# A change to a kernel

A Trainium2 kernel in raw Bass. Each change is traced through the code before it is run; then its result is given, and at the end why.

## The inputs

From the reference program:

~~~python
kernel_name = 'mk_gnn_preln_d2_gnn_r8_71c7cb'
~~~

The reference program's inputs, by name, type and shape:

~~~text
x: float32 [1024, 512]
src: int32 [16384]
dst: int32 [16384]
L0_gnn_Wq: float32 [512, 512]
L0_gnn_bq: float32 [512]
L0_gnn_Wk: float32 [512, 512]
L0_gnn_bk: float32 [512]
L0_gnn_Wv: float32 [512, 512]
L0_gnn_bv: float32 [512]
L1_gnn_W1: float32 [512, 512]
L1_gnn_b1: float32 [512]
L1_gnn_gamma: float32 [512]
L1_gnn_beta: float32 [512]
L1_gnn_W2: float32 [512, 512]
L1_gnn_b2: float32 [512]
~~~

## The kernel

This version passes the check below. Parts that the changes do not touch are left out, as marked.

~~~python
from contextlib import ExitStack
import concourse.bass as bass
from concourse import mybir
P = 128
N = 1024
D = 512
E = 16384
NT = N // P
KC = D // P
NCH = E // P
HALF = 512
WIN = 64
NW = N // WIN
UNROLL = 4
RING = 4
ORDER = (14, 15) + tuple(range(14))
ITEM_BANKS = 4
LOADS = 2
XT = 4
EXACT = 4096.0
SCALE = float(D) ** -0.5
NEG = -1.0e6
EPS = 1e-5
ALU = mybir.AluOpType
ACT = mybir.ActivationFunctionType
AX = mybir.AxisListType
F32 = mybir.dt.float32
F32R = mybir.dt.float32r
BF16 = mybir.dt.bfloat16
F16 = mybir.dt.float16
I32 = mybir.dt.int32
I16 = mybir.dt.int16
U8 = mybir.dt.uint8
def gnn_kernel(nc, x, src, dst, Wq, bq, Wk, bk, Wv, bv, W1, b1, gamma, beta, W2, b2, out):
    ctx = ExitStack()
    def sb(name, shape, dt, where=ctx):
        return where.enter_context(nc.sbuf_tensor(name, shape, dt))
    def shared(*groups):
        made = []
        for g in groups:
            s = ExitStack()
            made += [sb(name, shape, dt, s) for name, shape, dt in g]
            s.close()
        return made
    def hold(name, kib):
        sb(name, [P, 256 * kib], F32)
    hT, pT, w2, _, w2_raw, g32 = shared(
        [("hT", [P, 2, KC, N], F32R)],
        [("pT", [P, 2, 2, NT, P], F32R), ("w2", [P, 2, KC, D], F32R)],
        [("pT_place", [P, 2, 2, NT, P], F32R), ("w2_raw", [P, 2, KC, D], F32)],
        [("g32", [P, KC, N], F32)])
    hold("region_hT", 32)
    wA, wA_raw, x1 = shared([("wA", [P, 2, KC, D], F32R)],
                            [("wA_raw", [P, 2, KC, D], F32)],
                            [("x1", [P, NT, D], F32)])
    hold("region_wA", 16)
    wB, wB_raw = shared([("wB", [P, 2, KC, D], F32R)], [("wB_raw", [P, 2, KC, D], F32)])
    hold("region_wB", 16)
    qh, _, src_oh, edge_i, edge_f, chunk1, hit, reach = shared(
        [("qh", [P, NT, 2, KC * P], F32R)],
        [("qh_first_half", [P, NT // 2, 2, KC * P], F32R), ("src_oh", [P, RING, UNROLL, HALF], BF16)],
        [("edge_i", [P, 2, P], I32), ("edge_f", [P, 2, P], F32), ("chunk1", [P, 2, NCH], F32),
         ("hit", [P, 2, NCH], F32), ("reach", [P, 2, NCH], F32)])
    hold("region_qh", 32)
    kT, cnt = shared([("kT", [P, 2, KC, N], F32R)], [("cnt", [P, NT, N], F32R)])
    hold("region_kT", 32)
    v, zT = shared([("v", [P, NT, 2, D], F32R)], [("zT", [P, 2, KC, N], F32R)])
    hold("region_v", 32)
    T = sb("T", [P, 2, N], F32)
    cnt16 = sb("cnt16", [P, NT, N], I16)
    adj = sb("adj", [P, NT, N], U8)
    xt = sb("xt", [P, XT, D], F32)
    ht, iota = shared([("ht", [P, D], F32)], [("iota", [P, HALF], F16)])
    hold("region_ht", 2)
    vb, iota_w, dcol, drel = shared([("vb", [P, 2, D], F32)],
                                    [("iota_w", [P, 2 * WIN, UNROLL], F16), ("dcol", [P, NCH + UNROLL], F16),
                                     ("drel", [P, 3, NCH + UNROLL], F16)])
    hold("region_vb", 4)
    dst_oh = sb("dst_oh", [P, RING, P, UNROLL], BF16)
    ecol = sb("ecol", [P, NCH + UNROLL], F32)
    hnT, res, res_h, adjT = shared(
        [("hnT", [P, 2, KC * P], F32R)],
        [("res", [P, HALF], F32R), ("res_h", [P, 2, P], F32R)],
        [("adjT", [P, 2, N], BF16)])
    hold("region_hnT", 4)
    bias_row = sb("bias_row", [P, 2, D], F32)
    ident = sb("ident", [P, P], F32)
    identb = sb("identb", [P, P], BF16)
    zerob = sb("zerob", [P, P], BF16)
    half_pow = sb("half_pow", [P, NT], F32)
    bcol = sb("bcol", [P, 4, KC], F32)
    win0 = sb("win0", [P, 2], F32)
    ext = sb("ext", [P, 2], F32)
    lim = sb("lim", [P, 5], F32)
    lohi = sb("lohi", [1, NW], I32)
    bnst1 = sb("bnst1", [P, NT, 6], F32)
    bnag1 = sb("bnag1", [P, NT, 2], F32)
# ... lines 98 to 107 left out
    bnc = sb("bnc", [P, 4, KC], F32)
    ps = ctx.enter_context(nc.psum_tensor("ps", [P, 8, HALF], F32))
    bank = lambda b: ps[:, b, :]
    sem_names = """
    ident_zeroed ident_ready zeros_ready pad_ready iota_ready tables_ready consts
    dst_in src_in ext_ready ext_ps edge_f_ready ecol_ps ecol_ready drel_ready lim_ready lim_ps bounds_ready
    x_in0 x_in1 x_in2 x_in3 bk_in bcol_in bias_in b1_in
    wA_in0 wA_in1 wB_in0 wB_in1 w2_in0 w2_in1 w00_hi w_hi w_lo wp_lo
    bn1_ready ln_coef h_ready item_ps item_hi item_lo hT_half_used
    onehots onehots_used c_done c16 adjT_ready loops_added adj_ps adj_evac
    deg_ready degm_ready degm_ps flag_ready dinv_ready
    s_ps mask_set masked top_ready exp_done rinv_ready pT_ps p_hi p_lo pv_ps xb_ready x1_ready
    bn_ready ln2_coef h2_ready h2T_ps h2T_hi h2T_lo w1_ps h1_tmp h1_hi h1_lo
    cnt_act cnt_dve bc_ps bc_ready agg1_ps g_ready g_stats z_coef z_ready z_hi z_lo
    w2_ps h2b_tmp h2b_hi h2b_lo agg2_ps out_ready out_done0 out_done1 out_done2 out_done3
    res_ready res_used pool_step dve_step
    """.split()
    S = {n: ctx.enter_context(nc.semaphore(n)) for n in sem_names}
    first_items = [("h", t, 0) for t in range(KC)]
    first_keys = [("k", 0, c) for c in range(KC)]
    ahead = [first_keys, [],
             [("v", 0, 0), ("h", 4, 0)], [("v", 1, 0), ("h", 5, 0)], [("v", 2, 0), ("h", 6, 0)], [("v", 3, 0), ("h", 7, 0)],
             [("v", 4, 0)], [("k", 1, 0), ("k", 1, 1)], [("k", 1, 2), ("k", 1, 3)], [("v", 5, 0)], [("v", 6, 0)],
             [("v", 7, 0)], [("q", 0, 0)], [("q", 0, 1)], [("q", 0, 2)], [("q", 0, 3)]]
    items = first_items + sum(ahead, []) + [("q", 1, c) for c in range(KC)]
    nth = lambda item: items.index(item) + 1
    item_bank = lambda item: 2 + item[2] if item in first_keys else 4 + items.index(item) % ITEM_BANKS
    adj_bank = lambda i: 2 + i % 2
    block_of = lambda i: ORDER[2 * i] // 2
    def item_dest(item, part):
        what, n, c = item
        if what == "h":
            return hT[:, part, :, n * P:(n + 1) * P]
        if what == "k":
            return kT[:, part, c, n * HALF:(n + 1) * HALF]
        if what == "q":
            return qh[:, 4 * n:4 * n + 4, part, c * P:(c + 1) * P]
        return v[:, n, part, :]
    def item_ps(item):
        ps_ = bank(item_bank(item))
        if item[0] == "h":
            return ps_.rearrange("p (k n) -> p k n", k=KC)
        return ps_.rearrange("p (t n) -> p t n", t=4) if item[0] == "q" else ps_
    weights = [(Wk, wA, wA_raw, "wA_in", 16), (Wv, wB, wB_raw, "wB_in", 16), (Wq, wA, wA_raw, "wA_in", 32),
               (W1, wB, wB_raw, "wB_in", 32), (W2, w2, w2_raw, "w2_in", 16)]
    w_hi_count = lambda i, j: i * LOADS + j
    def weight_load(i, j, what):
        k = KC // LOADS
        w, raw = weights[i][1:3]
        at, part = {"hi": (w, 0), "lo": (w, 1), "raw": (raw, 1)}[what]
        return at[:, part, j * k:(j + 1) * k, :]
    ACT_COUNTS, DVE_COUNTS = (0, 1, 2, 3), (4, 5, 6, 7)
    block = ctx.enter_context(nc.Block())
    @block.sync
    def _(sp):
        sp.dma_start(edge_i[:, 0, :], dst.rearrange("(c j) -> c j", j=P)).then_inc(S["dst_in"], 16)
        sp.dma_start(edge_i[:, 1, :], src.rearrange("(c j) -> c j", j=P)).then_inc(S["src_in"], 16)
        def load_x(n):
            if XT <= n < NT + XT:
                sp.wait_ge(S["h_ready"], n - XT + 1)
            if n >= NT + XT:
                sp.wait_ge(S["x1_ready"], n - NT - XT + 1)
            sp.dma_start(xt[:, n % XT, :], x[(n % NT) * P:(n % NT + 1) * P, :]).then_inc(S[f"x_in{n % XT}"], 16)
        def load_w(i):
            k = KC // LOADS
            for j in range(LOADS):
                sp.dma_start(weight_load(i, j, "raw"), weights[i][0].rearrange("(k p) n -> p k n", p=P)[
                    :, j * k:(j + 1) * k, :]).then_inc(S[f"{weights[i][3]}{j}"], 16)
        for t in range(XT):
            load_x(t)
        load_w(0)
        sp.dma_start(bcol[:, 1, :], bk.rearrange("(c p) -> p c", p=P),
                     allow_slow_non_contiguous=True).then_inc(S["bk_in"], 16)
        load_w(1)
        for i, b in ((0, bq), (2, gamma), (3, beta)):
            sp.dma_start(bcol[:, i, :], b.rearrange("(c p) -> p c", p=P),
                         allow_slow_non_contiguous=True).then_inc(S["bcol_in"], 16)
        for t in range(XT, NT):
            load_x(t)
        sp.dma_start(bias_row[:, 0, :], bv.rearrange("(o n) -> o n", o=1).to_broadcast([P, D])).then_inc(S["bias_in"], 16)
        sp.dma_start(bias_row[:, 1, :], b1.rearrange("(o n) -> o n", o=1).to_broadcast([P, D])).then_inc(S["b1_in"], 16)
        for t in range(XT):
            load_x(NT + t)
        sp.wait_ge(S["item_ps"], nth(("k", 1, KC - 1)))
        load_w(2)
        sp.wait_ge(S["item_ps"], nth(("v", NT - 1, 0)))
        load_w(3)
        sp.wait_ge(S["item_ps"], len(items))
        load_w(4)
        for t in range(XT, NT):
            load_x(NT + t)
        sp.wait_ge(S["xb_ready"], NT)
        sp.dma_start(bias_row[:, 0, :], b2.rearrange("(o n) -> o n", o=1).to_broadcast([P, D])).then_inc(S["bias_in"], 16)
        for t in range(NT):
            sp.wait_ge(S["out_ready"], t + 1)
            sp.dma_start(out[t * P:(t + 1) * P, :], xt[:, t % XT, :]).then_inc(S[f"out_done{t % XT}"], 16)
        for u in range(XT):
            sp.wait_ge(S[f"out_done{u}"], 16 * NT // XT)
    @block.gpsimd
    def _(pool):
        def pw(out_, in_, w):
            return pool.tensor_tensor(out_, in_, half_pow[:, 0:w], ALU.pow)
        pool.memset(ident[:, :], 0.0).then_inc(S["ident_zeroed"], 1)
        pool.iota(iota_w[:, :, :].rearrange("p (a d) u -> p a d u", a=2), pattern=[[N, 2], [1, WIN], [0, UNROLL]], base=0,
                  channel_multiplier=0, allow_small_or_imprecise_dtypes=True)
        pool.iota(win0[:, 0:1], pattern=[[0, 1]], base=0, channel_multiplier=WIN,
                  allow_small_or_imprecise_dtypes=True)
        pool.iota(win0[:, 1:2], pattern=[[0, 1]], base=WIN - 1, channel_multiplier=WIN,
                  allow_small_or_imprecise_dtypes=True)
        pool.iota(chunk1[:, 0, :], pattern=[[1, NCH]], base=1, channel_multiplier=0,
# ... lines 218 to 222 left out
        pool.affine_select(out=ident[:, :], in_=ident[:, :], compare_op=ALU.not_equal, fill=1.0, base=0,
                           pattern=[[-1, P]], channel_multiplier=1).then_inc(S["ident_ready"], 1)
        pool.iota(iota[:, :], pattern=[[1, HALF]], base=0, channel_multiplier=0,
                  allow_small_or_imprecise_dtypes=True).then_inc(S["iota_ready"], 1)
        pool.memset(half_pow[:, :], -0.5)
        pool.wait_ge(S["ident_ready"], 1)
        pool.tensor_copy(identb[:, :], ident[:, :]).then_inc(S["consts"], 1)
        n_steps = [0]
        def step(ins):
            n_steps[0] += 1
            ins.then_inc(S["pool_step"], 1)
            pool.wait_ge(S["pool_step"], n_steps[0])
        def ln1(t):
            p = slice(t, t + 2)
            pool.wait_ge(S["bn1_ready"], t + 2)
            pool.tensor_scalar(lnc[:, 0, p], bnag1[:, p, 0], -1.0, 0.0, ALU.mult, ALU.add)
            step(pool.tensor_scalar(lnc[:, 1, p], bnag1[:, p, 1], 1.0, EPS, ALU.mult, ALU.add))
            step(pw(lnc[:, 2, p], lnc[:, 1, p], 2))
            pool.tensor_tensor(lnc[:, 3, p], lnc[:, 0, p], lnc[:, 2, p], ALU.mult).then_inc(S["ln_coef"], 2)
        def split_w(i, loads=range(LOADS)):
            for j in loads:
                pool.wait_ge(S["w_hi"], w_hi_count(i, j))
                pool.tensor_tensor(weight_load(i, j, "lo"), weight_load(i, j, "raw"), weight_load(i, j, "hi").bitcast(F32),
                                   ALU.subtract).then_inc(S["wp_lo"], 1)
# ... lines 247 to 250 left out
        def add_bv(t):
            n = NT + t
            if t == 0:
                pool.wait_ge(S["bias_in"], 16)
            pool.wait_ge(S[f"x_in{n % XT}"], 16 * (n // XT + 1))
            pool.tensor_tensor(xt[:, n % XT, :], xt[:, n % XT, :], bias_row[:, 0, :], ALU.add).then_inc(S["xb_ready"], 1)
        def mask_fill(t):
            if t >= 2:
                pool.wait_ge(S["pT_ps"], t - 1)
            pool.memset(T[:, t % 2, :], NEG / SCALE).then_inc(S["mask_set"], 1)
        def ln2_coef(t):
            pool.wait_ge(S["bn_ready"], t + 1)
            step(pool.tensor_scalar(lnb[:, 0, t:t + 1], bnag[:, t, 1:2], 1.0, EPS, ALU.mult, ALU.add))
            step(pw(lnb[:, 1, t:t + 1], lnb[:, 0, t:t + 1], 1))
            pool.tensor_scalar(lnb[:, 2, t:t + 1], bnag[:, t, 0:1], lnb[:, 1, t:t + 1], -1.0, ALU.mult,
                               ALU.mult).then_inc(S["ln2_coef"], 1)
# ... lines 267 to 290 left out
    def _(act):
        def split_w(i, loads=range(LOADS)):
            for j in loads:
                act.wait_ge(S[f"{weights[i][3]}{j}"], weights[i][4])
                act.activation(weight_load(i, j, "hi"), weight_load(i, j, "raw"),
                               ACT.Copy).then_inc(S["w_hi"], 1)
        def layer_norm(t):
            act.wait_ge(S["ln_coef"], t + 1)
            if t >= KC:
                act.wait_ge(S["item_ps"], nth(("h", t - KC, 0)))
            act.activation(T[:, (t % KC) // 2, (t % 2) * D:(t % 2 + 1) * D], xt[:, t % XT, :], ACT.Relu,
                           bias=lnc[:, 3, t:t + 1], scale=lnc[:, 2, t:t + 1]).then_inc(S["h_ready"], 1)
        def counts(i):
            w = ORDER[i]
            rows = slice(w % 2 * WIN, (w % 2 + 1) * WIN)
            act.wait_ge(S["c_done"], i + 1)
            for a in range(2):
                act.activation(cnt16[rows, w // 2, a * HALF:(a + 1) * HALF], ps[a * WIN:(a + 1) * WIN, i % 2, :], ACT.Copy,
                               accum_out=degp[rows, a, w // 2:w // 2 + 1]).then_inc(S["c16"], 1)
        def adj_out(i):
            act.wait_ge(S["adj_ps"], i + 1)
            act.activation(adj[:, :, block_of(i) * P:(block_of(i) + 1) * P],
                           bank(adj_bank(i)).bitcast(BF16).rearrange("p (s n) -> p s n", s=NT),
                           ACT.Copy).then_inc(S["adj_evac"], 1)
        def hi_of(item):
            what, n, c = item
            act.wait_ge(S["item_ps"], nth(item))
            if what in "kq":
                if item == ("q", 1, 0):
                    act.wait_ge(S["c_done"], NW)
                act.activation(item_dest(item, 0), item_ps(item), ACT.Identity,
                               bias=bcol[:, "qk".index(what), c:c + 1]).then_inc(S["item_hi"], 1)
            else:
                act.activation(item_dest(item, 0), item_ps(item), ACT.Copy).then_inc(S["item_hi"], 1)
        for t in range(KC):
            layer_norm(t)
# ... lines 327 to 331 left out
        for i in range(NW):
            if i == 0:
                counts(i)
            for item in ahead[i]:
                hi_of(item)
            if i > 0:
                counts(i)
            if i < 2:
                layer_norm(KC + 2 * i)
                layer_norm(KC + 2 * i + 1)
            if i >= 4 and i % 2 == 0:
                adj_out(i // 2 - 2)
            if i == 10:
                split_w(2)
                act.wait_ge(S["bcol_in"], 48)
        adj_out(NT - 2)
        adj_out(NT - 1)
        hi_of(("q", 1, 0))
        def softmax_exp(t):
            act.wait_ge(S["top_ready"], t + 1)
            act.activation(T[:, t % 2, :], T[:, t % 2, :], ACT.Exp, bias=smx[:, 1, t:t + 1], scale=SCALE,
                           accum_out=smx[:, 2, t:t + 1]).then_inc(S["exp_done"], 1)
        def p_hi(t):
            act.wait_ge(S["pT_ps"], t + 1)
            if t >= 2:
                act.wait_ge(S["pv_ps"], t - 1)
            act.activation(pT[:, t % 2, 0, :, :], ps[:, 4:6, :].rearrange("p a (k n) -> p (a k) n", n=P),
                           ACT.Copy).then_inc(S["p_hi"], 1)
        def h2_relu(t):
            act.wait_ge(S["ln2_coef"], t + 1)
            if t >= 1:
                act.wait_ge(S["h2T_ps"], t)
            act.activation(ht[:, :], x1[:, t, :], ACT.Relu, bias=lnb[:, 2, t:t + 1],
                           scale=lnb[:, 1, t:t + 1]).then_inc(S["h2_ready"], 1)
        def h2T_hi(t):
            act.wait_ge(S["h2T_ps"], t + 1)
            if t >= 1:
                act.wait_ge(S["w1_ps"], t)
            act.activation(hnT[:, 0, :], bank(7), ACT.Copy).then_inc(S["h2T_hi"], 1)
        def h1_hi(t):
            act.wait_ge(S["h1_tmp"], t + 1)
            act.activation(qh[:, t, 0, :], vb[:, t % 2, :], ACT.Copy, scale=dinv[:, t:t + 1]).then_inc(S["h1_hi"], 1)
        def count_parts(blocks):
            for b in blocks:
                act.activation(cnt[:, b, :], cnt16[:, b, :], ACT.Copy).then_inc(S["cnt_act"], 1)
        act.wait_ge(S["dinv_ready"], 1)
        for i in range(NT + 2):
            if i >= 2:
                h2_relu(i - 2)
                h2T_hi(i - 2)
            if i == 1:
                hi_of(("q", 1, 2))
                act.wait_ge(S["hT_half_used"], 1)
            if 1 <= i <= NT:
# ... lines 386 to 394 left out
            if i == NT + 1:
                act.wait_ge(S["bc_ps"], 1)
                act.activation(T[:, 1, :], ps[:, 4:6, :].rearrange("p a n -> p (a n)"),
                               ACT.Copy).then_inc(S["bc_ready"], 1)
            if i >= 2:
                h1_hi(i - 2)
            if 0 <= i - 3 < LOADS:
                split_w(4, (i - 3,))
            if i == NT - 1:
                act.wait_ge(S["s_ps"], NT)
                act.wait_ge(S["loops_added"], NT)
                count_parts(ACT_COUNTS)
        for c in range(KC):
# ... lines 408 to 410 left out
            act.wait_ge(S["z_ready"], c + 1)
            act.activation(zT[:, 0, c, :], g32[:, c, :], ACT.Copy).then_inc(S["z_hi"], 1)
        for t in range(NT):
            act.wait_ge(S["h2b_tmp"], t + 1)
            act.activation(qh[:, t, 0, :], vb[:, t % 2, :], ACT.Copy, scale=dinv[:, t:t + 1]).then_inc(S["h2b_hi"], 1)
    @block.vector
    def _(dve):
        n_steps = [0]
        def step(ins):
            n_steps[0] += 1
            ins.then_inc(S["dve_step"], 1)
            dve.wait_ge(S["dve_step"], n_steps[0])
# ... lines 423 to 427 left out
        dve.wait_ge(S["src_in"], 16)
        step(dve.tensor_scalar(edge_f[:, 1, :], edge_i[:, 1, :], float(HALF), float(N), ALU.is_ge, ALU.mult))
        step(dve.tensor_tensor(edge_f[:, 0, :], edge_f[:, 1, :], edge_i[:, 0, :], ALU.add))
        dve.scalar_tensor_tensor(out=edge_f[:, 1, :], in0=edge_f[:, 1, :], scalar=-0.5, in1=edge_i[:, 1, :], op0=ALU.mult,
                                 op1=ALU.add).then_inc(S["edge_f_ready"], 1)
        def stats(t):
            for u in (t, t + 1):
                dve.wait_ge(S[f"x_in{u % XT}"], 16 * (u // XT + 1))
                ins = dve.bn_stats(bnst1[:, u, :], xt[:, u % XT, :])
            step(ins)
            for u in (t, t + 1):
                dve.bn_aggr(bnag1[:, u, :], bnst1[:, u:u + 1, :]).then_inc(S["bn1_ready"], 1)
# ... lines 440 to 443 left out
        low, high = (bank(1)[:, a * P:(a + 1) * P] for a in range(2))
        step(dve.tensor_scalar(hit[:, 0, :], low, win0[:, 1:2], None, ALU.is_le))
        step(dve.scalar_tensor_tensor(out=hit[:, 1, :], in0=high, scalar=win0[:, 0:1], in1=hit[:, 0, :], op0=ALU.is_ge,
                                      op1=ALU.mult))
# ... lines 448 to 454 left out
        dve.wait_ge(S["ecol_ps"], 1)
        dve.tensor_copy(dcol[:, 0:NCH], bank(3)[:, 0:NCH]).then_inc(S["ecol_ready"], 1)
        dve.tensor_copy(ecol[:, 0:NCH], bank(3)[:, P:P + NCH]).then_inc(S["ecol_ready"], 1)
        dve.wait_ge(S["wA_in0"], 16)
        dve.tensor_copy(weight_load(0, 0, "hi"), weight_load(0, 0, "raw")).then_inc(S["w00_hi"], 1)
        dve.wait_ge(S["lim_ps"], 1)
        dve.tensor_scalar(lohi[0:1, :], bank(0)[0:1, 0:NW], float(NCH), None, ALU.add).then_inc(S["bounds_ready"], 1)
        dve.wait_ge(S["bounds_ready"], 1)
        dve.wait_ge(S["ecol_ready"], 2)
        def adj_cols(i):
            dve.wait_ge(S["c16"], 4 * (i + 1))
            if i >= 2:
                dve.wait_ge(S["adj_ps"], i - 1)
            b = block_of(i)
            dve.tensor_scalar(adjT[:, i % 2, :], cnt16[:, b, :], 1.0, None, ALU.min).then_inc(S["adjT_ready"], 1)
            dve.wait_ge(S["adjT_ready"], i + 1)
            dve.tensor_tensor(cnt16[:, b, b * P:(b + 1) * P], cnt16[:, b, b * P:(b + 1) * P], identb[:, :],
                              ALU.add).then_inc(S["loops_added"], 1)
        def split_w(i, j):
            if (i, j) == (0, 0):
                dve.wait_ge(S["w00_hi"], 1)
            else:
                dve.wait_ge(S["w_hi"], w_hi_count(i, j))
            dve.tensor_tensor(weight_load(i, j, "lo"), weight_load(i, j, "raw"),
                              weight_load(i, j, "hi").bitcast(F32), ALU.subtract).then_inc(S["w_lo"], 1)
        def lo_of(item):
            what, n, c = item
            dve.wait_ge(S["item_hi"], nth(item))
            hi = item_dest(item, 0).bitcast(F32)
            if what in "kq":
                dve.scalar_tensor_tensor(out=item_dest(item, 1), in0=item_ps(item),
                                         scalar=bcol[:, "qk".index(what), c:c + 1], in1=hi, op0=ALU.add,
                                         op1=ALU.subtract).then_inc(S["item_lo"], 1)
            else:
                dve.tensor_tensor(item_dest(item, 1), item_ps(item), hi, ALU.subtract).then_inc(S["item_lo"], 1)
# ... lines 490 to 494 left out
        def targets_of(i):
            if i >= 1:
                dve.wait_ge(S["drel_ready"], i)
            dve.tensor_scalar(drel[:, i % 3, :], dcol[:, :], float(-WIN * ORDER[i]), None,
                              ALU.add).then_inc(S["drel_ready"], 1)
        def bounds_of(i):
            return dve.value_load(lohi[0:1, ORDER[i]:ORDER[i] + 1], min_val=256, max_val=257 * NCH)
        def onehots(i, bounds):
            first, end = bounds & 255, bounds >> 8
            dve.wait_ge(S["drel_ready"], i + 1)
            with dve.Fori(first, end, UNROLL) as c:
                k = dve.snap(made, min_val=0, max_val=NW * NCH // UNROLL)
                slot = k & (RING - 1)
                dve.wait_ge(S["onehots_used"], k + 1)
                for j in range(UNROLL):
                    dve.tensor_scalar(src_oh[:, bass.ds(slot, 1), j, :].rearrange("p a n -> p (a n)"), iota[:, :],
                                      ecol[:, bass.ds(c + j, 1)], None, ALU.is_equal)
                dve.tensor_tensor(dst_oh[:, bass.ds(slot, 1), :, :].rearrange("p a n u -> p (a n) u"), iota_w[:, :, :],
                                  drel[:, i % 3, bass.ds(c, UNROLL)].rearrange("p (o u) -> p o u", o=1).to_broadcast(
                                      [P, P, UNROLL]), ALU.is_equal).then_inc(S["onehots"], 1)
                dve.reg_add(made, made, 1)
        targets_of(0)
# ... lines 517 to 522 left out
        for i in range(NW):
# ... lines 524 to 527 left out
                for item in ahead[i - 2]:
                    lo_of(item)
            now = bounds
            if i + 1 < NW:
                targets_of(i + 1)
                bounds = bounds_of(i + 1)
            onehots(i, now)
            if i < 2:
                stats(KC + 2 * i)
            if i >= 3 and i % 2 == 1:
                adj_cols((i - 3) // 2)
            if i == 11:
                split_w(2, 0)
                split_w(2, 1)
                dve.wait_ge(S["bcol_in"], 48)
        for i in range(NW - 2, NW):
            for item in ahead[i]:
                lo_of(item)
        adj_cols(NT - 1)
        step(dve.scalar_tensor_tensor(out=deg[:, :], in0=degp[:, 0, :], scalar=1.0, in1=degp[:, 1, :], op0=ALU.add,
                                      op1=ALU.add))
        dve.tensor_reduce(degm[:, 0:1], deg[:, :], AX.X, ALU.max).then_inc(S["degm_ready"], 1)
        dve.sem_inc(S["deg_ready"], 1)
        lo_of(("q", 1, 0))
        def large_flag():
            dve.wait_ge(S["degm_ps"], 1)
            step(dve.tensor_reduce(degm[0:1, 1:2], bank(6)[0:1, 0:P], AX.X, ALU.max))
            step(dve.tensor_scalar(degm[0:1, 2:3], degm[0:1, 1:2], EXACT, None, ALU.is_gt))
            dve.tensor_copy(flag[0:1, 0:1], degm[0:1, 2:3]).then_inc(S["flag_ready"], 1)
        def mask_and_max(t):
            dve.wait_ge(S["mask_set"], t + 1)
            dve.wait_ge(S["s_ps"], t + 1)
            dve.copy_predicated(T[:, t % 2, :], adj[:, t, :],
                                ps[:, 2 * (t % 2):2 * (t % 2) + 2, :].rearrange("p a n -> p (a n)")
                                ).then_inc(S["masked"], 1)
            dve.wait_ge(S["masked"], t + 1)
            step(dve.tensor_reduce(smx[:, 0, t:t + 1], T[:, t % 2, :], AX.X, ALU.max))
            dve.tensor_scalar(smx[:, 1, t:t + 1], smx[:, 0, t:t + 1], -SCALE, None, ALU.mult).then_inc(S["top_ready"], 1)
        def p_lo(t):
            dve.wait_ge(S["p_hi"], t + 1)
            dve.tensor_tensor(pT[:, t % 2, 1, :, :], ps[:, 4:6, :].rearrange("p a (k n) -> p (a k) n", n=P),
                              pT[:, t % 2, 0, :, :].bitcast(F32), ALU.subtract).then_inc(S["p_lo"], 1)
            dve.wait_ge(S["exp_done"], t + 1)
            dve.reciprocal(smx[:, 3, t:t + 1], smx[:, 2, t:t + 1]).then_inc(S["rinv_ready"], 1)
        def residual(t):
            n = NT + t
            dve.wait_ge(S["xb_ready"], t + 1)
            dve.wait_ge(S["rinv_ready"], t + 1)
            dve.wait_ge(S["pv_ps"], t + 1)
            dve.scalar_tensor_tensor(out=x1[:, t, :], in0=bank(6), scalar=smx[:, 3, t:t + 1], in1=xt[:, n % XT, :],
                                     op0=ALU.mult, op1=ALU.add).then_inc(S["x1_ready"], 1)
            dve.wait_ge(S["x1_ready"], t + 1)
            step(dve.bn_stats(bnst[:, 0, :], x1[:, t, :]))
            dve.bn_aggr(bnag[:, t, :], bnst[:, 0:1, :]).then_inc(S["bn_ready"], 1)
            dve.wait_ge(S["bn_ready"], t + 1)
        def h2T_lo(t):
            dve.wait_ge(S["h2T_hi"], t + 1)
            dve.tensor_tensor(hnT[:, 1, :], bank(7), hnT[:, 0, :].bitcast(F32), ALU.subtract).then_inc(S["h2T_lo"], 1)
        def h1_out(t):
            dve.wait_ge(S["w1_ps"], t + 1)
            dve.tensor_tensor(vb[:, t % 2, :], bank(7), bias_row[:, 1, :], ALU.add).then_inc(S["h1_tmp"], 1)
            dve.wait_ge(S["h1_hi"], t + 1)
            dve.scalar_tensor_tensor(out=qh[:, t, 1, :], in0=vb[:, t % 2, :], scalar=dinv[:, t:t + 1],
                                     in1=qh[:, t, 0, :].bitcast(F32), op0=ALU.mult,
                                     op1=ALU.subtract).then_inc(S["h1_lo"], 1)
        dve.wait_ge(S["b1_in"], 16)
        for i in range(NT + 2):
# ... lines 595 to 598 left out
            if 1 <= i <= NT:
                p_lo(i - 1)
            if i == 1:
                lo_of(("q", 1, 3))
            if i == 0:
                lo_of(("q", 1, 1))
                large_flag()
            if i < NT:
                mask_and_max(i)
            if i >= 2:
                h1_out(i - 2)
            if i == NT - 1:
                dve.wait_ge(S["loops_added"], NT)
                for b in DVE_COUNTS:
                    dve.tensor_copy(cnt[:, b, :], cnt16[:, b, :]).then_inc(S["cnt_dve"], 1)
            if 1 <= i <= NT:
                residual(i - 1)
        def z_lo(c):
            dve.wait_ge(S["z_hi"], c + 1)
            dve.tensor_tensor(zT[:, 1, c, :], g32[:, c, :], zT[:, 0, c, :].bitcast(F32),
                              ALU.subtract).then_inc(S["z_lo"], 1)
        dve.wait_ge(S["flag_ready"], 1)
        large = dve.value_load(flag[0:1, 0:1], min_val=0, max_val=1)
        def rest_of_counts(g, cols, h_cols=None):
            with dve.If(large > 0):
                with dve.Fori(0, NT) as d:
                    dve.wait_ge(S["res_used"], d + g * NT + 1)
                    w = cols.stop - cols.start
                    if h_cols:
                        dve.tensor_copy(res_h[:, :, :], qh[:, bass.ds(d, 1), :, h_cols].rearrange(
                            "p t a n -> p (t a) n").bitcast(F32))
                    dve.tensor_tensor(res[:, 0:w], cnt16[:, bass.ds(d, 1), cols].rearrange("p t n -> p (t n)"),
                                      cnt[:, bass.ds(d, 1), cols].rearrange("p t n -> p (t n)").bitcast(F32),
                                      ALU.subtract).then_inc(S["res_ready"], 1)
        dve.wait_ge(S["cnt_act"], len(ACT_COUNTS))
        dve.wait_ge(S["bc_ready"], 1)
        for c in range(KC):
            for n in range(2):
                g = 2 * c + n
                rest_of_counts(g, slice(n * HALF, (n + 1) * HALF), slice(c * P, (c + 1) * P))
                dve.wait_ge(S["agg1_ps"], g + 1)
                dve.tensor_tensor(g32[:, c, n * HALF:(n + 1) * HALF], bank(g),
                                  T[:, 1, n * HALF:(n + 1) * HALF], ALU.mult).then_inc(S["g_ready"], 1)
                dve.wait_ge(S["g_ready"], g + 1)
                step(dve.bn_stats(bnst[:, n, :], g32[:, c, n * HALF:(n + 1) * HALF]))
            dve.bn_aggr(bnag[:, c, :], bnst[:, :, :]).then_inc(S["g_stats"], 1)
            dve.wait_ge(S["g_stats"], c + 1)
# ... lines 646 to 669 left out
    def _(pe):
        def three(out_, stat, mov, first, last):
            pe.matmul(out_, stat(1), mov(0), start=first, stop=False)
            pe.matmul(out_, stat(0), mov(1), start=False, stop=False)
            return pe.matmul(out_, stat(0), mov(0), start=False, stop=last)
        pe.wait_ge(S["ident_ready"], 1)
        pe.wait_ge(S["ext_ready"], 1)
        for a in range(2):
            m = pe.transpose(bank(1)[:, a * P:(a + 1) * P], ext[:, a:a + 1].to_broadcast([P, P]), ident[:, :])
        m.then_inc(S["ext_ps"], 1)
        pe.wait_ge(S["edge_f_ready"], 1)
        for a in range(2):
            m = pe.transpose(bank(3)[:, a * P:(a + 1) * P], edge_f[:, a, :], ident[:, :])
        m.then_inc(S["ecol_ps"], 1)
        def adj_turn(i):
            pe.wait_ge(S["adjT_ready"], i + 1)
            if i < 2:
                pe.wait_ge(S["bounds_ready"], 1)
            if i >= 2:
                pe.wait_ge(S["adj_evac"], i - 1)
            for s in range(NT):
                m = pe.transpose(bank(adj_bank(i)).bitcast(BF16)[:, s * P:(s + 1) * P],
                                 adjT[:, i % 2, s * P:(s + 1) * P], identb[:, :])
            m.then_inc(S["adj_ps"], 1)
        pe.wait_ge(S["zeros_ready"], 1)
        pe.wait_ge(S["consts"], 1)
        pe.sem_inc(S["onehots_used"], RING)
        used = pe.alloc_register("used")
        pe.reg_mov(used, 0)
        def make(item):
            what, n, c = item
            i = nth(item)
            if i > ITEM_BANKS:
                pe.wait_ge(S["item_lo"], max(n for n, other in enumerate(items[:i - 1], 1)
                                             if item_bank(other) == item_bank(item)))
            if what == "h":
                pe.wait_ge(S["h_ready"], n + 1)
                for k in range(KC):
                    m = pe.transpose(bank(item_bank(item))[:, k * P:(k + 1) * P],
                                     T[:, (n % KC) // 2, (n % 2) * D + k * P:(n % 2) * D + (k + 1) * P], ident[:, :])
                m.then_inc(S["item_ps"], 1)
                return
            pe.wait_ge(S["item_lo"], nth(("h", n if what == "v" else 4 * n + 3, 0)))
            if (n, c) == (0, 0):
                pe.wait_ge(S["w_lo"], LOADS * ("kvq".index(what) + 1))
            if item == ("q", 1, 2):
                pe.wait_ge(S["flag_ready"], 1)
            for k in range(KC):
                if what == "v":
                    m = three(bank(item_bank(item)), lambda a: hT[:, a, k, n * P:(n + 1) * P],
                              lambda a: wB[:, a, k, :], k == 0, k == KC - 1)
                else:
                    m = three(bank(item_bank(item)), lambda a: wA[:, a, k, c * P:(c + 1) * P],
                              lambda a: hT[:, a, k, n * HALF:(n + 1) * HALF], k == 0, k == KC - 1)
                if (item, k) == (("q", 1, KC - 1), KC // 2 - 1):
                    m.then_inc(S["hT_half_used"], 1)
            m.then_inc(S["item_ps"], 1)
        def bounds_of(i):
            return pe.value_load(lohi[0:1, ORDER[i]:ORDER[i] + 1], min_val=256, max_val=257 * NCH)
        def counts(i, bounds):
            if i >= 2:
                pe.wait_ge(S["c16"], 2 * (i - 1))
            pe.matmul(ps[:, i % 2, 0:32], zerob[:, :], zerob[:, 0:32], start=True, stop=False, skip_group_check=True)
            first, end = bounds & 255, bounds >> 8
            with pe.Fori(first, end, UNROLL):
                k = pe.snap(used, min_val=0, max_val=NW * NCH // UNROLL)
                slot = k & (RING - 1)
                pe.wait_ge(S["onehots"], k + 1)
                for j in range(UNROLL):
                    m = pe.matmul(ps[:, i % 2, :], dst_oh[:, bass.ds(slot, 1), :, j].rearrange("p a n -> p (a n)"),
                                  src_oh[:, bass.ds(slot, 1), j, :].rearrange("p a n -> p (a n)"), start=False,
                                  stop=False, skip_group_check=True)
                m.then_inc(S["onehots_used"], 1)
                pe.reg_add(used, used, 1)
            pe.matmul(ps[:, i % 2, 0:32], zerob[:, :], zerob[:, 0:32], start=False, stop=True,
                      skip_group_check=True).then_inc(S["c_done"], 1)
        make(("h", 0, 0))
        make(("h", 1, 0))
# ... lines 748 to 750 left out
        make(("h", 3, 0))
        pe.wait_ge(S["bounds_ready"], 1)
        def keys_pass(c, part, other, ks, first=False, last=False):
            for k in ks:
                m = pe.matmul(bank(item_bank(first_keys[c])), wA[:, part, k, c * P:(c + 1) * P], hT[:, other, k, 0:HALF],
                              start=first and k == 0, stop=last and k == KC - 1)
            return m
        def finish_keys():
            pe.wait_ge(S["w_lo"], LOADS)
            for c in range(KC):
                keys_pass(c, 1, 0, range(KC), last=True).then_inc(S["item_ps"], 1)
# ... lines 762 to 776 left out
        for i in range(NW):
            if i >= 1:
                for item in ahead[i]:
                    make(item)
            now = bounds
            if i + 1 < NW:
                bounds = bounds_of(i + 1)
            counts(i, now)
            if i == 0:
                finish_keys()
            if i >= 4 and i % 2 == 0:
                adj_turn(i // 2 - 2)
        adj_turn(NT - 2)
        make(("q", 1, 0))
        adj_turn(NT - 1)
        def scores(t):
            if t == 0:
                pe.wait_ge(S["c16"], 2 * NW)
                pe.wait_ge(S["item_lo"], nth(("q", 0, KC - 1)))
            if t == 1:
                pe.wait_ge(S["adj_evac"], NT)
            if t == 4:
                pe.wait_ge(S["item_lo"], len(items))
            if t >= 2:
                pe.wait_ge(S["masked"], t - 1)
            for n in range(2):
                for k in range(KC):
                    if (n, k) == (1, KC - 1) and t >= 2:
                        h2_turn(t - 2)
                    m = three(bank(2 * (t % 2) + n), lambda a: qh[:, t, a, k * P:(k + 1) * P],
                              lambda a: kT[:, a, k, n * HALF:(n + 1) * HALF], k == 0, k == KC - 1)
            m.then_inc(S["s_ps"], 1)
        def p_turn(t):
            pe.wait_ge(S["exp_done"], t + 1)
            if t == 0:
                pe.wait_ge(S["item_lo"], nth(("q", 1, 1)))
            if t >= 1:
                pe.wait_ge(S["p_lo"], t)
            for k in range(NT):
                m = pe.transpose(ps[:, 4 + k // 4, (k % 4) * P:(k % 4 + 1) * P], T[:, t % 2, k * P:(k + 1) * P],
                                 ident[:, :])
            m.then_inc(S["pT_ps"], 1)
        def weighted_v(t):
            pe.wait_ge(S["p_lo"], t + 1)
            if t == 0:
                pe.wait_ge(S["item_lo"], nth(("q", 1, 2)))
            if t >= 1:
                pe.wait_ge(S["x1_ready"], t)
            for k in range(NT):
                m = three(bank(6), lambda a: pT[:, t % 2, a, k, :], lambda a: v[:, k, a, :], k == 0, k == NT - 1)
            m.then_inc(S["pv_ps"], 1)
        def h2_turn(t):
            pe.wait_ge(S["h2_ready"], t + 1)
            if t == 0:
                pe.wait_ge(S["item_lo"], nth(("q", 1, 3)))
            if t >= 1:
                pe.wait_ge(S["h1_tmp"], t)
            for k in range(KC):
                m = pe.transpose(bank(7)[:, k * P:(k + 1) * P], ht[:, k * P:(k + 1) * P], ident[:, :])
            m.then_inc(S["h2T_ps"], 1)
        def times_w1(t):
            pe.wait_ge(S["h2T_lo"], t + 1)
            if t == 0:
                pe.wait_ge(S["wp_lo"], LOADS)
            for k in range(KC):
                m = three(bank(7), lambda a: hnT[:, a, k * P:(k + 1) * P], lambda a: wB[:, a, k, :],
                          k == 0, k == KC - 1)
            m.then_inc(S["w1_ps"], 1)
        def rest_of_counts(g, product):
            with pe.If(large > 0):
                with pe.Fori(0, NT) as d:
                    pe.wait_ge(S["res_ready"], d + g * NT + 1)
                    product(1, d)
                    product(0, d).then_inc(S["res_used"], 1)
        def agg1(groups, ds):
            for g in groups:
                c, n = divmod(g, 2)
                for d in ds:
                    if g == 0:
                        pe.wait_ge(S["h1_lo"], d + 1)
                        if d in ACT_COUNTS:
                            pe.wait_ge(S["cnt_act"], ACT_COUNTS.index(d) + 1)
                        else:
                            pe.wait_ge(S["cnt_dve"], DVE_COUNTS.index(d) + 1)
                    for a in (1, 0):
                        last = d == NT - 1 and a == 0
# ... lines 863 to 888 left out
        early = (0, 4, 1, 5, 2, 3)
        pe.wait_ge(S["masked"], NT - 1)
        agg1((0, 1), early)
        h2_turn(NT - 2)
        p_turn(NT - 1)
        times_w1(NT - 2)
        weighted_v(NT - 1)
        pe.wait_ge(S["masked"], NT)
        agg1((2, 3), early)
        h2_turn(NT - 1)
# ... lines 899 to 910 left out
        def times_w2(t, ks):
            if 0 in ks:
                pe.wait_ge(S["g_ready"], t + 1)
            for k in ks:
                m = three(bank(t), lambda a: zT[:, a, k, t * P:(t + 1) * P], lambda a: w2[:, a, k, :],
                          k == 0, k == KC - 1)
            if KC - 1 in ks:
                m.then_inc(S["w2_ps"], 1)
# ... lines 919 to 925 left out
        for k in range(2, KC):
            pe.wait_ge(S["z_lo"], k + 1)
            for t in range(NT):
                times_w2(t, (k,))
        def agg2(t, ds):
            for d in ds:
                if t == 0:
# ... lines 933 to 950 left out
_INS = ["x", "src", "dst", "L0_gnn_Wq", "L0_gnn_bq", "L0_gnn_Wk", "L0_gnn_bk", "L0_gnn_Wv", "L0_gnn_bv",
        "L1_gnn_W1", "L1_gnn_b1", "L1_gnn_gamma", "L1_gnn_beta", "L1_gnn_W2", "L1_gnn_b2"]
def kernel(**inputs):
# ... lines 954 to 958 left out
    for name in _INS:
        a = np.ascontiguousarray(inputs[name])
        arrays[name + "_in"] = a
        args.append(nc.dram_tensor(name + "_in", a.shape, mybir.dt.from_np(a.dtype), kind="ExternalInput").ap())
    args.append(nc.dram_tensor("out_0", (N, D), F32, kind="ExternalOutput").ap())
# ... lines 964 to 967 left out
~~~

## The check

Each version is built for the chip and then run in the instruction-level simulator with its race detector on. The run must end, and the outputs must be finite and agree with the reference within bounds. A version can fail by a data race, a semaphore race, a deadlock, NaN or inf, wrong values, a read of memory that it has not written, or a refusal by the build. The simulator fills memory that was never written with NaN and refuses most reads of bytes that still belong to an earlier tile. The race detector takes semaphore waits and drains, with what follows from them, as order. Queue order serves between TensorE's matmuls and transposes, except in the row-tile case below; on another engine it does not order a compute instruction's write after an earlier compute instruction's read, whatever the distance. It also counts as data races, when nothing orders them, two engines on one PSUM bank and 32-partition quadrant, reads included; two matmuls from different row tiles of one tiling mode into one bank and quadrant; and two Pool instructions in which different Q7 cores both read or both write the same 16 partitions, the cores being counted from each operand's start partition. A wait on an engine's compute instruction covers its earlier compute instructions. Most reads of SBUF or PSUM bytes last written under another tensor's name are refused, padding included.

## Change 1, to the kernel above

~~~diff
--- before.py
+++ after.py
@@ -17,6 +17,7 @@
 ITEM_BANKS = 4
 LOADS = 2
 XT = 4
+ADJ = 4
 EXACT = 4096.0
 SCALE = float(D) ** -0.5
 NEG = -1.0e6
@@ -30,7 +31,6 @@
 F16 = mybir.dt.float16
 I32 = mybir.dt.int32
 I16 = mybir.dt.int16
-U8 = mybir.dt.uint8
 def gnn_kernel(nc, x, src, dst, Wq, bq, Wk, bk, Wv, bv, W1, b1, gamma, beta, W2, b2, out):
     ctx = ExitStack()
     def sb(name, shape, dt, where=ctx):
@@ -67,8 +67,8 @@
     v, zT = shared([("v", [P, NT, 2, D], F32R)], [("zT", [P, 2, KC, N], F32R)])
     hold("region_v", 32)
     T = sb("T", [P, 2, N], F32)
-    cnt16 = sb("cnt16", [P, NT, N], I16)
-    adj = sb("adj", [P, NT, N], U8)
+    cnt16 = sb("cnt16", [P, NT, NT, P], I16)
+    adj = sb("adj", [P, ADJ, N], I16)
     xt = sb("xt", [P, XT, D], F32)
     ht, iota = shared([("ht", [P, D], F32)], [("iota", [P, HALF], F16)])
     hold("region_ht", 2)
@@ -78,10 +78,9 @@
     hold("region_vb", 4)
     dst_oh = sb("dst_oh", [P, RING, P, UNROLL], BF16)
     ecol = sb("ecol", [P, NCH + UNROLL], F32)
-    hnT, res, res_h, adjT = shared(
+    hnT, res, res_h = shared(
         [("hnT", [P, 2, KC * P], F32R)],
-        [("res", [P, HALF], F32R), ("res_h", [P, 2, P], F32R)],
-        [("adjT", [P, 2, N], BF16)])
+        [("res", [P, HALF], F32R), ("res_h", [P, 2, P], F32R)])
     hold("region_hnT", 4)
     bias_row = sb("bias_row", [P, 2, D], F32)
     ident = sb("ident", [P, P], F32)
@@ -114,7 +113,7 @@
     x_in0 x_in1 x_in2 x_in3 bk_in bcol_in bias_in b1_in
     wA_in0 wA_in1 wB_in0 wB_in1 w2_in0 w2_in1 w00_hi w_hi w_lo wp_lo
     bn1_ready ln_coef h_ready item_ps item_hi item_lo hT_half_used
-    onehots onehots_used c_done c16 adjT_ready loops_added adj_ps adj_evac
+    onehots onehots_used c_done c16 loops_added adj_in
     deg_ready degm_ready degm_ps flag_ready dinv_ready
     s_ps mask_set masked top_ready exp_done rinv_ready pT_ps p_hi p_lo pv_ps xb_ready x1_ready
     bn_ready ln2_coef h2_ready h2T_ps h2T_hi h2T_lo w1_ps h1_tmp h1_hi h1_lo
@@ -132,8 +131,6 @@
     items = first_items + sum(ahead, []) + [("q", 1, c) for c in range(KC)]
     nth = lambda item: items.index(item) + 1
     item_bank = lambda item: 2 + item[2] if item in first_keys else 4 + items.index(item) % ITEM_BANKS
-    adj_bank = lambda i: 2 + i % 2
-    block_of = lambda i: ORDER[2 * i] // 2
     def item_dest(item, part):
         what, n, c = item
         if what == "h":
@@ -168,6 +165,13 @@
             if n >= NT + XT:
                 sp.wait_ge(S["x1_ready"], n - NT - XT + 1)
             sp.dma_start(xt[:, n % XT, :], x[(n % NT) * P:(n % NT + 1) * P, :]).then_inc(S[f"x_in{n % XT}"], 16)
+        def turn_counts(t):
+            if t == 0:
+                sp.wait_ge(S["c16"], 2 * NW)
+            if t >= ADJ:
+                sp.wait_ge(S["masked"], t - ADJ + 1)
+            sp.dma_start_transpose(adj[:, t % ADJ, :].rearrange("p (b n) -> p b n", b=NT),
+                                   cnt16[:, t, :, :].rearrange("p b n -> p (b n)")).then_inc(S["adj_in"], 16)
         def load_w(i):
             k = KC // LOADS
             for j in range(LOADS):
@@ -192,10 +196,14 @@
         load_w(2)
         sp.wait_ge(S["item_ps"], nth(("v", NT - 1, 0)))
         load_w(3)
+        for t in range(ADJ):
+            turn_counts(t)
         sp.wait_ge(S["item_ps"], len(items))
         load_w(4)
         for t in range(XT, NT):
             load_x(NT + t)
+            if t >= 4:
+                turn_counts(t)
         sp.wait_ge(S["xb_ready"], NT)
         sp.dma_start(bias_row[:, 0, :], b2.rearrange("(o n) -> o n", o=1).to_broadcast([P, D])).then_inc(S["bias_in"], 16)
         for t in range(NT):
@@ -305,13 +313,9 @@
             rows = slice(w % 2 * WIN, (w % 2 + 1) * WIN)
             act.wait_ge(S["c_done"], i + 1)
             for a in range(2):
-                act.activation(cnt16[rows, w // 2, a * HALF:(a + 1) * HALF], ps[a * WIN:(a + 1) * WIN, i % 2, :], ACT.Copy,
+                act.activation(cnt16[rows, a * KC:(a + 1) * KC, w // 2, :],
+                               ps[a * WIN:(a + 1) * WIN, i % 2, :].rearrange("p (s n) -> p s n", n=P), ACT.Copy,
                                accum_out=degp[rows, a, w // 2:w // 2 + 1]).then_inc(S["c16"], 1)
-        def adj_out(i):
-            act.wait_ge(S["adj_ps"], i + 1)
-            act.activation(adj[:, :, block_of(i) * P:(block_of(i) + 1) * P],
-                           bank(adj_bank(i)).bitcast(BF16).rearrange("p (s n) -> p s n", s=NT),
-                           ACT.Copy).then_inc(S["adj_evac"], 1)
         def hi_of(item):
             what, n, c = item
             act.wait_ge(S["item_ps"], nth(item))
@@ -339,13 +343,9 @@
             if i < 2:
                 layer_norm(KC + 2 * i)
                 layer_norm(KC + 2 * i + 1)
-            if i >= 4 and i % 2 == 0:
-                adj_out(i // 2 - 2)
             if i == 10:
                 split_w(2)
                 act.wait_ge(S["bcol_in"], 48)
-        adj_out(NT - 2)
-        adj_out(NT - 1)
         hi_of(("q", 1, 0))
         def softmax_exp(t):
             act.wait_ge(S["top_ready"], t + 1)
@@ -373,7 +373,7 @@
             act.activation(qh[:, t, 0, :], vb[:, t % 2, :], ACT.Copy, scale=dinv[:, t:t + 1]).then_inc(S["h1_hi"], 1)
         def count_parts(blocks):
             for b in blocks:
-                act.activation(cnt[:, b, :], cnt16[:, b, :], ACT.Copy).then_inc(S["cnt_act"], 1)
+                act.activation(cnt[:, b, :].rearrange("p (s n) -> p s n", n=P), cnt16[:, :, b, :], ACT.Copy).then_inc(S["cnt_act"], 1)
         act.wait_ge(S["dinv_ready"], 1)
         for i in range(NT + 2):
             if i >= 2:
@@ -461,14 +461,9 @@
         dve.tensor_scalar(lohi[0:1, :], bank(0)[0:1, 0:NW], float(NCH), None, ALU.add).then_inc(S["bounds_ready"], 1)
         dve.wait_ge(S["bounds_ready"], 1)
         dve.wait_ge(S["ecol_ready"], 2)
-        def adj_cols(i):
-            dve.wait_ge(S["c16"], 4 * (i + 1))
-            if i >= 2:
-                dve.wait_ge(S["adj_ps"], i - 1)
-            b = block_of(i)
-            dve.tensor_scalar(adjT[:, i % 2, :], cnt16[:, b, :], 1.0, None, ALU.min).then_inc(S["adjT_ready"], 1)
-            dve.wait_ge(S["adjT_ready"], i + 1)
-            dve.tensor_tensor(cnt16[:, b, b * P:(b + 1) * P], cnt16[:, b, b * P:(b + 1) * P], identb[:, :],
+        def add_loops(b):
+            dve.wait_ge(S["adj_in"], 16 * (b + 1))
+            dve.tensor_tensor(cnt16[:, b, b, :], cnt16[:, b, b, :], identb[:, :],
                               ALU.add).then_inc(S["loops_added"], 1)
         def split_w(i, j):
             if (i, j) == (0, 0):
@@ -534,8 +529,6 @@
             onehots(i, now)
             if i < 2:
                 stats(KC + 2 * i)
-            if i >= 3 and i % 2 == 1:
-                adj_cols((i - 3) // 2)
             if i == 11:
                 split_w(2, 0)
                 split_w(2, 1)
@@ -543,7 +536,7 @@
         for i in range(NW - 2, NW):
             for item in ahead[i]:
                 lo_of(item)
-        adj_cols(NT - 1)
+        dve.wait_ge(S["c16"], 2 * NW)
         step(dve.scalar_tensor_tensor(out=deg[:, :], in0=degp[:, 0, :], scalar=1.0, in1=degp[:, 1, :], op0=ALU.add,
                                       op1=ALU.add))
         dve.tensor_reduce(degm[:, 0:1], deg[:, :], AX.X, ALU.max).then_inc(S["degm_ready"], 1)
@@ -556,8 +549,9 @@
             dve.tensor_copy(flag[0:1, 0:1], degm[0:1, 2:3]).then_inc(S["flag_ready"], 1)
         def mask_and_max(t):
             dve.wait_ge(S["mask_set"], t + 1)
+            dve.wait_ge(S["adj_in"], 16 * (t + 1))
             dve.wait_ge(S["s_ps"], t + 1)
-            dve.copy_predicated(T[:, t % 2, :], adj[:, t, :],
+            dve.copy_predicated(T[:, t % 2, :], adj[:, t % ADJ, :],
                                 ps[:, 2 * (t % 2):2 * (t % 2) + 2, :].rearrange("p a n -> p (a n)")
                                 ).then_inc(S["masked"], 1)
             dve.wait_ge(S["masked"], t + 1)
@@ -605,12 +599,13 @@
                 large_flag()
             if i < NT:
                 mask_and_max(i)
+                add_loops(i)
             if i >= 2:
                 h1_out(i - 2)
             if i == NT - 1:
                 dve.wait_ge(S["loops_added"], NT)
                 for b in DVE_COUNTS:
-                    dve.tensor_copy(cnt[:, b, :], cnt16[:, b, :]).then_inc(S["cnt_dve"], 1)
+                    dve.tensor_copy(cnt[:, b, :].rearrange("p (s n) -> p s n", n=P), cnt16[:, :, b, :]).then_inc(S["cnt_dve"], 1)
             if 1 <= i <= NT:
                 residual(i - 1)
         def z_lo(c):
@@ -627,8 +622,10 @@
                     if h_cols:
                         dve.tensor_copy(res_h[:, :, :], qh[:, bass.ds(d, 1), :, h_cols].rearrange(
                             "p t a n -> p (t a) n").bitcast(F32))
-                    dve.tensor_tensor(res[:, 0:w], cnt16[:, bass.ds(d, 1), cols].rearrange("p t n -> p (t n)"),
-                                      cnt[:, bass.ds(d, 1), cols].rearrange("p t n -> p (t n)").bitcast(F32),
+                    dve.tensor_tensor(res[:, 0:w].rearrange("p (s n) -> p s n", n=P),
+                                      cnt16[:, cols.start // P:cols.stop // P, bass.ds(d, 1), :].rearrange(
+                                          "p s t n -> p (s t) n"),
+                                      cnt[:, bass.ds(d, 1), cols].rearrange("p t (s n) -> p (t s) n", n=P).bitcast(F32),
                                       ALU.subtract).then_inc(S["res_ready"], 1)
         dve.wait_ge(S["cnt_act"], len(ACT_COUNTS))
         dve.wait_ge(S["bc_ready"], 1)
@@ -681,16 +678,6 @@
         for a in range(2):
             m = pe.transpose(bank(3)[:, a * P:(a + 1) * P], edge_f[:, a, :], ident[:, :])
         m.then_inc(S["ecol_ps"], 1)
-        def adj_turn(i):
-            pe.wait_ge(S["adjT_ready"], i + 1)
-            if i < 2:
-                pe.wait_ge(S["bounds_ready"], 1)
-            if i >= 2:
-                pe.wait_ge(S["adj_evac"], i - 1)
-            for s in range(NT):
-                m = pe.transpose(bank(adj_bank(i)).bitcast(BF16)[:, s * P:(s + 1) * P],
-                                 adjT[:, i % 2, s * P:(s + 1) * P], identb[:, :])
-            m.then_inc(S["adj_ps"], 1)
         pe.wait_ge(S["zeros_ready"], 1)
         pe.wait_ge(S["consts"], 1)
         pe.sem_inc(S["onehots_used"], RING)
@@ -784,17 +771,11 @@
             counts(i, now)
             if i == 0:
                 finish_keys()
-            if i >= 4 and i % 2 == 0:
-                adj_turn(i // 2 - 2)
-        adj_turn(NT - 2)
         make(("q", 1, 0))
-        adj_turn(NT - 1)
         def scores(t):
             if t == 0:
                 pe.wait_ge(S["c16"], 2 * NW)
                 pe.wait_ge(S["item_lo"], nth(("q", 0, KC - 1)))
-            if t == 1:
-                pe.wait_ge(S["adj_evac"], NT)
             if t == 4:
                 pe.wait_ge(S["item_lo"], len(items))
             if t >= 2:
~~~

### Trace

1. Hunks in order.
- `ADJ = 4` added; `U8` removed.
- `cnt16` becomes [P, 8, 8, 128] I16; `adj` becomes [P, 4, 1024] I16; `adjT` leaves the `hnT` region.
- Semaphores `adjT_ready`, `adj_ps`, `adj_evac` removed, `adj_in` added; `adj_bank`, `block_of` removed.
- SP: new `turn_counts(t)`, a DMA transpose from `cnt16[:, t]` to `adj[:, t % 4]`, +16 on `adj_in`; called for t = 0..3 after `load_w(3)` and for t = 4..7 after each `load_x(NT + t)`.
- ACT: `counts` writes `cnt16[rows, 4a:4a+4, w // 2, :]`; `adj_out` and its calls removed; `count_parts` reads `cnt16[:, :, b, :]`.
- DVE: `adj_cols` replaced by `add_loops(b)`; a wait `c16 >= 32` before `deg`; `mask_and_max` waits on `adj_in` and reads `adj[:, t % 4]`; the `cnt` copy and `rest_of_counts` reindexed.
- PE: `adj_turn`, its calls and the `adj_evac` wait in `scores(1)` removed (banks 2, 3).

2. Space. `cnt16` stays 8·8·128·2 = 16384 bytes. `adj` was 8·1024·1 = 8192 and is 4·1024·2 = 8192. The `hnT` region is held at 4 KiB as before. No growth.

3. Legality of the transpose. The Trainium skill, DMA: Bandwidth & Descriptors, asks for an SP or ACT queue, an SBUF destination, a partition count that is a multiple of 16, 32-byte alignment, and a 2-byte dtype, naming bf16 and fp16. The queue is SP, `adj` is SBUF, 128 partitions, slots 2048 bytes apart. I16 is 2 bytes, but the Trainium skill does not say whether the build takes int16; a refusal here stays possible. All transposes come from SP, a single stream. The I16 mask of `copy_predicated` is an integer SBUF operand starting at partition 0, beside one PSUM input.

4. Layout. `counts` with w = 14, a = 0 writes rows 0:64, source blocks 0:4, target block 7; a = 1 writes source blocks 4:8. Sixteen windows times two halves cover all of `cnt16`, and `c16` ends at 32. So `cnt16[p, s, b, n]` is old `cnt16[p, b, s*128 + n]`. The transpose of `cnt16[:, t]` is meant to give `adj[n, b, p]`, the old `adj[n, t, b*128 + p]` with the raw count for `min(count, 1)`. The diagonal block `cnt16[:, b, b, :]` matches the old slice. The readers' views agree in shape: [P, 8, 128] for the copies, [P, 4, 128] in `rest_of_counts` when `cols` spans `HALF` columns.

5. First writes and reads of `cnt16`. `turn_counts(0)` has `sp.wait_ge(S["c16"], 2 * NW)`, and later transposes are issued behind that wait. The new DVE wait on 32 replaces the `c16 >= 4 * 8` of `adj_cols(7)` ahead of the `degp` read. Both close.

6. Reuse of `adj` slots. t = 4 overwrites slot 0 after `masked >= 1`; t = 7 overwrites slot 3 after `masked >= 4`. `masked` is raised by the `copy_predicated` that read the slot, so the write after read is ordered.

7. The increments of `adj_in`. SP runs `sp.wait_ge(c16, 32)`, then issues transposes 0, 1, 2, 3 with no wait between them: `t == 0` is false and `t >= ADJ` is false for t = 1..3. Four DMAs are in flight, each adding 16 to the one semaphore, 0 to 64 in total. The first waiter is `mask_and_max(0)`: `dve.wait_ge(S["adj_in"], 16 * (t + 1))`, value 16. Does 16 mean that transpose 0 has landed? The same skill page says that a DMA's 16 arrives as separate increments from engines that finish independently, that completion is not first-in-first-out per issuing engine, and that two DMAs in flight on one semaphore can fill each other's count, hence one semaphore per slot in flight. Here 16 can be reached by transpose 1 alone, or by parts of all four. No line orders transposes 1..3 after the wait at 16: their issue hangs on `c16` alone, never on `masked` or `adj_in`. The kernel's streams on `x_in0..3`, `wA_in0/1` and `out_done0..3` differ in just this: these semaphores are one per slot. The wait at 16 can be met by different increments, a semaphore race.

8. Later trips. t = 1 waits for 32 and t = 2 for 48, with transposes up to 3 issued and 4 possibly so. Transpose 4 follows `masked >= 1`, so it is not ordered with the wait at 64 for t = 3 either. t = 7 waits for 128, the total of all eight, and is the only unambiguous wait. Behind each unsound wait lie two unordered accesses: `copy_predicated` reading `adj[:, t % 4]` against the DMA's write, and `add_loops(b)` writing `cnt16[:, b, b, :]` against the DMA's read. Both come after the wait in DVE's stream.

9. Deadlock? Transposes 0..3 need `c16 >= 32`, which ACT reaches without SP's later work. `turn_counts(4)` sits behind `item_ps >= len(items)` and `load_x(12)`, which waits `x1_ready >= 1`, from `residual(0)` in DVE trip i = 1. `mask_and_max(4)` is in trip 4, later. `turn_counts(7)` needs `x1_ready >= 4` (trip 4) and `masked >= 4` (trip 3); its waiter is in trip 7. `add_loops(7)` precedes `loops_added >= 8` in the same trip, and ACT's wait for 8 depends on it one way only in the printed lines. PE's main loop is left out. No cycle shows.

10. Waits removed with the PE block. `adj_turn` held `adjT_ready`, `bounds_ready`, `adj_evac`. `scores(1)` writes banks 2 and 3, whose remaining earlier users are `ecol` and the first keys. Those reads precede `item_lo >= nth(("q", 0, 3))`, waited at t = 0, which covers DVE's earlier instructions and, through `item_hi`, ACT's. `bounds_ready` is still waited after `make(("h", 3, 0))`. Closed.

11. Neighbours of `add_loops` on DVE. It follows the `tensor_scalar` on `smx` and precedes `h1_out`; neither touches `cnt16`. The copies to `cnt` wait on `loops_added >= NT` on both engines. Its inputs both start at partition 0.

12. Weighing. A refusal of the int16 transpose or of its 3-D destination would come first, but nothing printed shows it, so it is only possible. The shared `adj_in` is unsound on every schedule: four transposes are issued unordered with the wait for 16. The data races on `adj` and `cnt16` follow from that wait and are met after it. The forecast is a semaphore race at the wait on `adj_in` in `mask_and_max(0)`.

Verdict before the run: it fails with a semaphore race (chance of passing: 4 in 100).

### Result

The version failed with a semaphore race.

~~~text
SemaphoreRace: DVE (I-2256) waits for semaphore $148 adj_in >= 16, which can be met by SP (I-91) (incremented it to 16) and also by SP (I-94) (incremented it to 64): on hardware the wait may pass after either.
~~~

## Trying a fix

Step 7 found this: the DVE wait for `adj_in` >= 16 can be met by SP's I-91, which brought it to 16, or by I-94, which brought it to 64. Each slot of `adj` needs its own semaphore and count, in both `mask_and_max` and `add_loops`.

~~~diff
--- before.py
+++ after.py
@@ -114,5 +114,5 @@
     wA_in0 wA_in1 wB_in0 wB_in1 w2_in0 w2_in1 w00_hi w_hi w_lo wp_lo
     bn1_ready ln_coef h_ready item_ps item_hi item_lo hT_half_used
-    onehots onehots_used c_done c16 loops_added adj_in
+    onehots onehots_used c_done c16 loops_added adj_in0 adj_in1 adj_in2 adj_in3
     deg_ready degm_ready degm_ps flag_ready dinv_ready
     s_ps mask_set masked top_ready exp_done rinv_ready pT_ps p_hi p_lo pv_ps xb_ready x1_ready
@@ -172,5 +172,5 @@
                 sp.wait_ge(S["masked"], t - ADJ + 1)
             sp.dma_start_transpose(adj[:, t % ADJ, :].rearrange("p (b n) -> p b n", b=NT),
-                                   cnt16[:, t, :, :].rearrange("p b n -> p (b n)")).then_inc(S["adj_in"], 16)
+                                   cnt16[:, t, :, :].rearrange("p b n -> p (b n)")).then_inc(S[f"adj_in{t % ADJ}"], 16)
         def load_w(i):
             k = KC // LOADS
@@ -463,5 +463,5 @@
         dve.wait_ge(S["ecol_ready"], 2)
         def add_loops(b):
-            dve.wait_ge(S["adj_in"], 16 * (b + 1))
+            dve.wait_ge(S[f"adj_in{b % ADJ}"], 16 * (b // ADJ + 1))
             dve.tensor_tensor(cnt16[:, b, b, :], cnt16[:, b, b, :], identb[:, :],
                               ALU.add).then_inc(S["loops_added"], 1)
@@ -550,5 +550,5 @@
         def mask_and_max(t):
             dve.wait_ge(S["mask_set"], t + 1)
-            dve.wait_ge(S["adj_in"], 16 * (t + 1))
+            dve.wait_ge(S[f"adj_in{t % ADJ}"], 16 * (t // ADJ + 1))
             dve.wait_ge(S["s_ps"], t + 1)
             dve.copy_predicated(T[:, t % 2, :], adj[:, t % ADJ, :],
~~~

Each semaphore now has two transposes, t and t + 4. The second follows `masked >= t + 1`, hence the wait that counted the first, so even the later wait in `add_loops` is safe. Slots wait for 16, then 32. Three more semaphores are used and no memory. The remaining risk is a fault the race hid: the int16 transpose's layout, the int16 mask, or an ordering in left-out lines. None shows in the printed code, so a pass is likely. Chance of passing: 85 in 100.

The patched version passed the check.

The pass confirms the cure in the simulator: each slot's waits now count only its own transposes. The patched version was not run on a chip. The transposes stay in flight together, with no order added, nothing of the change given up and only three more semaphores used. The two waits were patched together, so no run shows that either hunk was needed alone. The printed code shows no other user of `adj_in` to mend.

## Why change 1 failed

The Trainium skill, DMA: Bandwidth & Descriptors, decides it: engines finish independently and two DMAs in flight on one semaphore can fill each other's count, so each slot in flight needs its own semaphore when a wait asks for less than their total. Before the change ACT wrote `adj`, and the wait on `item_hi` in `lo_of(("q", 1, 0))` covered those writes; `adjT_ready` ordered the loop add after the read of `cnt16`. That page reports stale reads on trn2 from a shared semaphore, so a chip could mask with an unfinished slot.

The trace in hindsight. The verdict was right, and step 7 decided it. One clause of step 8 is false for t = 1: transpose 4 cannot be issued before the wait for 32, since it sits behind `load_x(12)` and `x1_ready >= 1`, raised by `residual(0)` after `mask_and_max(1)` and `add_loops(1)`. That wait is unsound through transposes 0..3 alone; the clause holds for t = 2. The doubt of steps 3 and 12 about the int16 transpose and its 3-D destination is settled for the build, since the patched version keeps both operands. Its pass also bears out the layout of step 4 in the simulator on the paths that ran, and shows that once the waits are sound no data race is reported there on `adj` and `cnt16`; it does not contradict step 8, which spoke of the unsound waits. Steps 9 and 10 rested partly on left-out lines: PE's calls of `scores`, a part before its loop over `NW`, and some calls of `lo_of` and `hi_of`.

To carry over. When a change adds a ring of DMAs into several slots, check whether two can be in flight on one semaphore while a wait asks for less than their total; if so, give each slot its own semaphore, or wait for the total. Any further DMA on the same semaphore must be ordered after the earlier count's wait, or after the increments that the wait counted.
